# A change to a kernel

A Trainium2 kernel in Tile for eight cores. Each change is traced through the code before it is run; then its result is given, and at the end why.

## The inputs

From the reference program:

~~~python
kernel_name = 'mk_decoder_preln_d1_seqx_r4_ddf99a'
~~~

The reference program's inputs, by name, type and shape, before any split over the cores:

~~~text
x: bfloat16 [16, 256, 256]
ctx_1024: bfloat16 [16, 256, 256]
L0_attn_w_qkv: bfloat16 [256, 768]
L0_attn_w_out: bfloat16 [256, 256]
L0_xattn_igate_kernel: bfloat16 [768, 4]
L0_xattn_igate_bias: bfloat16 [4]
L0_xattn_fgate_kernel: bfloat16 [768, 4]
L0_xattn_fgate_bias: bfloat16 [4]
L0_xattn_outnorm_scale: bfloat16 [256]
L0_ffn_centroids: bfloat16 [16, 256]
L0_ffn_expert_biases: bfloat16 [16]
L0_ffn_Wr: bfloat16 [16, 256, 256]
L0_ffn_br: bfloat16 [16, 256]
L0_ffn_Ws: bfloat16 [2, 256, 256]
L0_ffn_bs: bfloat16 [2, 256]
~~~

## The kernel

This version passes the check below. Parts that the changes do not touch are left out, as marked.

~~~python
import ml_dtypes
import numpy as np
import concourse.bass as bass
import concourse.tile as tile
from concourse import mybir
F32 = mybir.dt.float32
BF16 = mybir.dt.bfloat16
ALU = mybir.AluOpType
ACT = mybir.ActivationFunctionType
# ... lines 10 to 15 stand in the diff
        "x": (core, None, None),
        "ctx_1024": (core, None, None),
        "L0_ffn_Wr": (core, None, None),
    }
def _tables():
    inv = (1.0 / np.float32(10000.0) ** (np.arange(0, 16, 2, dtype=np.float32) / np.float32(16))).astype(np.float32)
    freqs = np.outer(np.arange(256, dtype=np.float32), inv).astype(np.float32)
    ct = np.repeat(np.cos(freqs), 2, axis=1)
    st = np.repeat(np.sin(freqs), 2, axis=1)
    st[:, 0::2] *= -1.0
# ... lines 26 to 38 stand in the diff
    ca = np.concatenate([ident, perm], axis=1).astype(ml_dtypes.bfloat16)
    cb = np.concatenate([mnat, mnat, mtr, mtr, cenb, ntri, -np.ones((128, 128)), hcol], axis=1).astype(ml_dtypes.bfloat16)
    return cs.astype(np.float32), nid, ca, cb
def kernel(tc, ins, outs):
# ... lines 43 to 50 left out
    V, S, G, T = nc.vector, nc.scalar, nc.gpsimd, nc.tensor
    cs_np, nid_np, ca_np, cb_np = _tables()
    d_cs = nc.inline_tensor(cs_np, name="c_cs")
    d_nid = nc.inline_tensor(nid_np, name="c_nid")
# ... lines 55 to 65 stand in the diff
        wq_sb = C.tile([P, 2, 768], BF16, name="wq_sb")
        nc.scalar.dma_start(out=wq_sb[:], in_=wqkv.rearrange("(c p) n -> p c n", p=P))
        ca = C.tile([P, 256], BF16, name="ca")
        nc.sync.dma_start(out=ca[:], in_=d_ca[:])
        S.preload_act_table_set("natural_log_exp_and_others")
        cst = C.tile([P, 256], F32, name="cst")
        nc.sync.dma_start(out=cst[:], in_=d_cs[:])
        nc.sync.dma_start(out=x_sb[:, 2:4, :], in_=xv[:, 2:4, :])
        wr_sb = C.tile([P, 2, 2, 256], BF16, name="wr_sb")
# ... lines 75 to 86 stand in the diff
        gbrow = C.tile([1, 8], BF16, name="gbrow")
        nc.sync.dma_start(out=gbrow[:, 0:4], in_=bfg.rearrange("(o h) -> o h", o=1))
        nc.sync.dma_start(out=gbrow[:, 4:8], in_=big_.rearrange("(o h) -> o h", o=1))
# ... lines 90 to 99 left out
        bss = C.tile([2, 256], BF16, name="bss")
        nc.sync.dma_start(out=bss[:], in_=bs[:, :])
# ... lines 102 to 108 stand in the diff
        one_c = C.tile([P, 1], F32, name="one_c")
        V.memset(one_c[:], 1.0)
        ones_row = C.tile([1, 256], BF16, name="ones_row")
# ... lines 112 to 134 stand in the diff
            pw = mm_tile([P, 512])
            for _ in range(n):
                T.matmul(pw[:, 0:cols], lhsT=junk[:, 0:128], rhs=junk[:, 0:cols], start=True, stop=True)
        g4s, ngs = [], []
        for t in range(4):
            g4 = C.tile([P, 4, 32], BF16, name=f"g4{t}")
            G.memset(g4[:].rearrange("p b c -> p (b c)").bitcast(F32), 0.0)
            g4s.append(g4)
        m2f = []
        for t in range(4):
            m = C.tile([P, 8], F32, name=f"m2f{t}")
            G.memset(m[:], 3.0e38)
            m2f.append(m)
        def rstd_of(src_tiles, n, tag):
            mv = W.tile([P, n, 2], F32, name=f"mv{tag}", tag=f"mv{tag}")
            sts = []
            for s in src_tiles:
                st = W.tile([P, 6], F32, name="bnst", tag="bnst", bufs=4)
# ... lines 153 to 163 left out
        def wprep(e):
            pt = tr_tile([P, 2, 256])
            for dc in range(2):
                for oc in range(2):
                    T.transpose(pt[:, dc, oc * 128 : oc * 128 + 128], wr_sb[:, e, oc, dc * 128 : dc * 128 + 128], ident)
            V.tensor_copy(out=wrt_my[:, e, :, :], in_=pt[:])
            if e == 0:
                return
            with tc.collective(replica_groups=[list(range(8))], shared_outs=[wrt[:]], sems=1) as cc:
                (recv,) = cc.sems
                inc = cc.remote_dma_broadcast_einops(
                    wrt[:], wrt_my[:].rearrange("p e c o -> p (e c o)"), remote_sem=recv, repeat="R p f -> S p R f"
                )
                cc.wait_inc(recv, inc, acquire=[wrt[:]])
        wpad = C.tile([P, 2, 32, 32], BF16, name="wpad")
        wqh = wq_sb[:, :, 0:512].rearrange("p c (h d) -> p c h d", d=16)
        def pad_weights(hs, copy):
            copy(out=wpad[:, :, hs, 0:16], in_=wqh[:, :, hs, :])
            for r in range(2):
                copy(out=wpad[:, :, hs, 16 + r : 32 : 2], in_=wqh[:, :, hs, 1 - r : 16 : 2])
        xnT = C.tile([P, 2, 512], BF16, name="xnT")
        kT = C.tile([P, 2, 4, 256], BF16, name="kT")
        qT1 = C.tile([P, 2, 4, 256], BF16, name="qT1")
        x1 = C.tile([P, 4, 256], F32, name="x1")
        x2 = C.tile([P, 4, 256], F32, name="x2")
        oscb = C.tile([P, 256], BF16, name="oscb")
        ctxT = C.tile([P, 2, 512], BF16, name="ctxT")
        wsT = C.tile([P, 2, 256], BF16, name="wsT")
        cenT = C.tile([P, 2, 16], BF16, name="cenT")
        wg8 = C.tile([P, 4, 8], BF16, name="wg8")
        def front_stats(b):
            return rstd_of([x_sb[:, t, :] for t in (2 * b, 2 * b + 1)], 2, "a")
        def normed(src, b, mv_rs):
            mv, rs = mv_rs
            xns = []
            for i in range(2):
                xn = W.tile([P, 256], BF16, name="xn", tag="xn", bufs=4)
# ... lines 201 to 212 stand in the diff
            gs = slice(2 * g2, 2 * g2 + 2)
            hb, dst = ((0, qcss[b][:, gs, :]), (16, kT[:, b, gs, :]))[side]
            pp = mm_tile([P, 2, 256])
            for k in range(2):
                h0 = hb + 8 * g2 + 4 * k
                for c in range(2):
                    T.matmul(
                        pp[:, k, :],
                        lhsT=wpad[:, c, h0 : h0 + 4, :].rearrange("p h d -> p (h d)"),
                        rhs=xnT[:, c, b * 256 : b * 256 + 256],
                        start=c == 0,
# ... lines 224 to 234 stand in the diff
                t = 2 * b + i
                for c in range(2):
                    T.matmul(pv[:, i, :], lhsT=xnT[:, c, t * 128 : t * 128 + 128], rhs=wq_sb[:, c, 512:768], start=c == 0, stop=c == 1)
            for i in range(2):
                S.copy(out=vaug[:, b, :, i, :, 0:16], in_=pv[:, i, :].rearrange("p (g h d) -> p g h d", g=4, h=4))
# ... lines 240 to 245 stand in the diff
                T.matmul(ps[:, jj, 0:256], lhsT=kT[r, b, g, 0:128], rhs=qT1[r, b, g, :], start=True, stop=True)
                T.matmul(ps[:, jj, 256:384], lhsT=kT[r, b, g, 128:256], rhs=qT1[r, b, g, 128:256], start=True, stop=True)
            return ps
        def probs(ps):
            pT = W.tile([P, 2, 512], BF16, name="pT", tag="pT", bufs=4)
            S.activation(out=pT[:, :, 0:384], in_=ps[:, :, 0:384], func=ACT.Exp, scale=0.25)
            dg = pT[:].rearrange("p j (a m) -> p j a m", a=2)[:, :, :, 0:128]
            G.affine_select(out=dg, in_=dg, pattern=[[0, 2], [0, 2], [1, 128]], compare_op=ALU.is_ge, fill=0.0, base=0, channel_multiplier=-1)
            return pT
        ria = C.tile([P, 2, 2, 16], F32, name="ria")
        on = C.tile([P, 2, 2, 2, 2, 64], BF16, name="on")
        oaccs = {}
        def pv_step(b, s_, pT):
            if s_ % 4 == 0:
                oaccs[b] = mm_tile([P, 2, 2, 4, 17])
            oacc = oaccs[b]
            g, jp = divmod(s_, 2)
            g2 = g % 2
# ... lines 264 to 268 left out
            if s_ % 4 == 3:
                ov = oacc[:].rearrange("p i g h d -> p (i g h) d")
# ... lines 271 to 279 left out
        def out_tr(b, i, copy):
            pt = tr_tile([P, 2, 128])
            for c in range(2):
                T.transpose(pt[:, c, :], on[:, b, c, i].rearrange("p g f -> p (g f)"), ident)
            oTs[b, i] = W.tile([P, 2, 128], BF16, name="oT", tag="oT", bufs=4)
            copy(out=oTs[b, i][:], in_=pt[:])
        def out_proj(b, i):
            t = 2 * b + i
            pa = mm_tile([P, 256])
# ... lines 289 to 315 stand in the diff
                    V.tensor_reduce(out=nm[:, 0:1], in_=sn[:, 0:128], axis=AX.X, op=ALU.max, negate=True)
                    V.tensor_reduce(out=nm[:, 1:2], in_=sn[:, 128:384], axis=AX.X, op=ALU.max, negate=True)
                    V.tensor_scalar(out=nm[:], in0=nm[:], scalar1=0.25, scalar2=None, op0=ALU.mult)
                    pb = W.tile([P, 384], BF16, name="pb", tag="pb", bufs=1)
                    S.activation(out=pb[:, 0:128], in_=sn[:, 0:128], func=ACT.Exp, scale=0.25, bias=nm[:, 0:1])
                    S.activation(out=pb[:, 128:384], in_=sn[:, 128:384], func=ACT.Exp, scale=0.25, bias=nm[:, 1:2])
                    pt = tr_tile([P, 384])
                    for k in range(3):
                        T.transpose(pt[:, 128 * k : 128 * k + 128], pb[:, 128 * k : 128 * k + 128], ident)
                    pT = W.tile([P, 384], BF16, name="pTr", tag="pTr", bufs=1)
                    V.tensor_copy(out=pT[:], in_=pt[:])
                    v0, v1 = va[:, 0, h, :], va[:, 1, h, :]
# ... lines 328 to 352 stand in the diff
            for k in range(2):
                T.transpose(pm[:, k, :], mx[:, k : k + 1], ident)
            m2 = W.tile([1, 2], F32, name="m2", tag="m2")
            V.tensor_reduce(out=m2[:, 0:1], in_=pm[:, 0, :], axis=AX.X, op=ALU.max)
            V.tensor_reduce(out=m2[:, 1:2], in_=pm[:, 1, :], axis=AX.X, op=ALU.min)
            lo = W.tile([1, 1], F32, name="lo", tag="lo")
            V.tensor_scalar(out=lo[:], in0=m2[:, 1:2], scalar1=1e-25, scalar2=None, op0=ALU.is_lt)
            fl = W.tile([1, 1], mybir.dt.int32, name="fl", tag="fl")
            V.scalar_tensor_tensor(out=fl[:], in0=m2[:, 0:1], scalar=1e15, in1=lo[:], op0=ALU.is_gt, op1=ALU.max)
            return fl
        def prep_ctxT(b):
            pt = tr_tile([P, 2, 256])
            for i in range(2):
                for c in range(2):
                    T.transpose(pt[:, c, i * 128 : i * 128 + 128], ctx_sb[:, 2 * b + i, c * 128 : c * 128 + 128], ident)
            V.tensor_copy(out=ctxT[:, :, b * 256 : b * 256 + 256], in_=pt[:])
        def prep_vc(b, copy):
            pv = mm_tile([P, 2, 256])
            for i in range(2):
                for c in range(2):
                    tk = slice((2 * b + i) * 128, (2 * b + i) * 128 + 128)
                    T.matmul(pv[:, i, c * 128 : c * 128 + 128], lhsT=ctxT[:, c, tk], rhs=cenb, start=True, stop=True)
            copy(out=vc[:, 2 * b : 2 * b + 2, :, :], in_=pv[:].rearrange("p i (h d) -> p i h d", d=64))
        def prep_gw():
# ... lines 377 to 385 stand in the diff
            po = mm_tile([P, 256])
            T.matmul(po[:], lhsT=ones_row[:, 0:128], rhs=osc_row[:], start=True, stop=True)
            V.tensor_copy(out=oscb[:], in_=po[:])
            pt = tr_tile([P, 2, 256])
            for dc in range(2):
                for oc in range(2):
                    T.transpose(pt[:, dc, oc * 128 : oc * 128 + 128], wsm[:, oc, dc * 128 : dc * 128 + 128], ident)
            V.tensor_scalar(out=wsT[:], in0=pt[:], scalar1=0.5, scalar2=None, op0=ALU.mult)
            pt = tr_tile([P, 2, 16])
            for c in range(2):
                T.transpose(pt[:, c, :], cen_sb[:, c * 128 : c * 128 + 128], ident[0:16, 0:16])
            V.tensor_copy(out=cenT[:], in_=pt[:])
# ... lines 398 to 476 stand in the diff
            o = b * 256
            qT = qTs[b]
            r = slice(64 * (h % 2), 64 * (h % 2) + 64)
            hp = h // 2
            pk = PB.tile([P, 384], F32, name="pk", tag="h", bufs=4)
            T.matmul(pk[:, 0:256], lhsT=ctxT[r, hp, o : o + 128], rhs=qT[r, hp, :], start=True, stop=True)
            T.matmul(pk[:, 256:384], lhsT=ctxT[r, hp, o + 128 : o + 256], rhs=qT[r, hp, 128:256], start=True, stop=True)
# ... lines 484 to 496 stand in the diff
            V.tensor_tensor(out=cm[:], in0=qks[:, hb, :], in1=D[:, 0:384], op=ALU.mult)
            return cm
        def values(b, h, cm):
            t0, t1_ = 2 * b, 2 * b + 1
# ... lines 501 to 507 stand in the diff
            T.matmul(cv[:, 1, h, :], lhsT=cm[:, 256:384], rhs=vc[:, t1_, h, :], start=False, stop=True)
            T.matmul(dn[:, 1, h : h + 1], lhsT=cm[:, 128:256], rhs=ones_col[:], start=True, stop=False)
            T.matmul(dn[:, 1, h : h + 1], lhsT=cm[:, 256:384], rhs=ones_col[:], start=False, stop=True)
# ... lines 511 to 524 stand in the diff
            V.reciprocal(out=r[:], in_=den[:])
            for i in range(2):
                V.tensor_reduce(out=ss[:, i], in_=sq[:, i], axis=AX.X, op=ALU.add)
            V.tensor_tensor(out=ss[:], in0=ss[:], in1=r[:], op=ALU.mult)
            V.tensor_tensor(out=ss[:], in0=ss[:], in1=r[:], op=ALU.mult)
            S.activation(out=ss[:], in_=ss[:], func=ACT.Ln, scale=1.0 / 64, bias=eps[:])
            S.activation(out=ss[:], in_=ss[:], func=ACT.Exp, scale=-0.5)
            V.tensor_tensor(out=r[:], in0=r[:], in1=ss[:], op=ALU.mult)
            nm = W.tile([P, 2, 4, 64], BF16, name="nm", tag="nm")
            for i, t in enumerate(Ts):
                V.tensor_tensor(out=nm[:, i], in0=cv[:, i], in1=r[:, i].unsqueeze(2).to_broadcast([P, 4, 64]), op=ALU.mult)
                nv = nm[:, i].rearrange("p h d -> p (h d)")
                V.tensor_tensor(out=nv, in0=nv, in1=oscb[:], op=ALU.mult)
                V.tensor_tensor(out=x2[:, t, :], in0=nv, in1=x1[:, t, :], op=ALU.add)
# ... lines 539 to 541 left out
        def moe_u(t):
            mv, rs = rstd_of([x2[:, t, :]], 1, "c")
            ub = W.tile([P, 256], BF16, name="ub", tag="ub")
            V.tensor_scalar(out=ub[:], in0=x2[:, t, :], scalar1=mv[:, 0, 0:1], scalar2=rs[:], op0=ALU.subtract, op1=ALU.mult)
            s1 = W.tile([P, 2], F32, name="s1", tag="s1")
            G.tensor_scalar(out=s1[:, 0:1], in0=rs[:], scalar1=1.0, scalar2=None, op0=ALU.add)
            G.tensor_tensor(out=s1[:, 1:2], in0=rs[:], in1=mv[:, 0, 0:1], op=ALU.mult)
            xu = W.tile([P, 256], F32, name="xu", tag="xu")
            G.tensor_scalar(out=xu[:], in0=x2[:, t, :], scalar1=s1[:, 0:1], scalar2=s1[:, 1:2], op0=ALU.mult, op1=ALU.subtract)
            pt = tr_tile([P, 2, 128])
            for c in range(2):
                T.transpose(pt[:, c, :], ub[:, c * 128 : c * 128 + 128], ident)
            uT = W.tile([P, 2, 128], BF16, name="uT", tag="uT")
            S.copy(out=uT[:], in_=pt[:])
            ms[t] = [uT, xu]
        def moe_route(t):
            uT, _ = ms[t]
            g4 = g4s[t]
            pr = mm_tile([P, 16])
# ... lines 561 to 615 left out
        def moe_out(t):
            xu, po = ms[t][1], ms[t][3]
            V.tensor_tensor(out=osb[:, t, :], in0=po[:], in1=xu[:], op=ALU.add)
        def gather(t):
            with tc.collective(replica_groups=[list(range(8))], shared_outs=[oall[:, t]], sems=1) as cc:
                (recv,) = cc.sems
                inc = cc.remote_dma_broadcast_einops(oall[:, t], osb[:, t, :], remote_sem=recv, repeat="R p f -> S p R f")
                cc.wait_inc(recv, inc, acquire=[oall[:, t]])
            b, i = divmod(t, 2)
# ... lines 625 to 669 stand in the diff
                for k, sb in enumerate(steps):
                    pTs.append(probs(pend[k]))
                    if k + 2 < 16:
                        pend.append(scores(PA, *steps[k + 2]))
                    if k > 0:
# ... lines 675 to 718 stand in the diff
                    moe_gu(PB, 0, k)
                moe_base(0)
# ... lines 721 to 723 left out
                for t in range(4):
                    if t + 1 < 4:
                        moe_gu(PB, t + 1, 0)
                        moe_gu(PB, t + 1, 1)
# ... lines 728 to 744 left out
~~~

## The check

Each version is built for the chip and then run in the instruction-level simulator with its race detector on. The run must end, and the outputs must be finite and agree with the reference within bounds. A version can fail by a data race, a semaphore race, a deadlock, NaN or inf, wrong values, a read of memory that it has not written, or a refusal by the build. The simulator fills memory that was never written with NaN and refuses most reads of bytes that still belong to an earlier tile. Tile gives a tile its slot at its first write; tiles of one tag take their slots in the order in which the code first writes them, while other ready work may be reordered; a deadlock over slots is found when the kernel is built.

## Change 1, to the kernel above

~~~diff
--- before.py
+++ after.py
@@ -10,6 +10,7 @@
 AX = mybir.AxisListType
 P = 128
 BIG = 1.0e30
+WARM_S = 2
 def input_shard_spec():
     core = ("core_a", "core_b", "hbm")
     return {
@@ -26,13 +27,13 @@
     cs = np.tile(np.concatenate([ct.T, st.T], axis=0), (4, 1))
     i = np.arange(128)
     ntri = np.where(i[:, None] <= i[None, :], -1.0, 0.0)
-    nid = -np.eye(8, dtype=np.float32)
+    nid = -np.eye(4, dtype=np.float32)
     ident = np.eye(128, dtype=np.float32)
     perm = ((i[:, None] // 32 == i[None, :] // 32) & (i[:, None] % 16 == i[None, :] % 16)).astype(np.float32)
     mnat = np.where(i[None, :] <= i[:, None], 0.0, -BIG)
     mtr = np.where(i[None, :] >= i[:, None], 0.0, -BIG)
-    hcol = np.zeros((128, 8), np.float32)
-    for h in range(8):
+    hcol = np.zeros((128, 4), np.float32)
+    for h in range(4):
         for j in range(2):
             hcol[32 * j + h, h] = 1.0
     cenb = ident - (i[:, None] // 64 == i[None, :] // 64) / 64.0
@@ -55,11 +56,19 @@
     d_ca = nc.inline_tensor(ca_np, name="c_ca")
     d_cb = nc.inline_tensor(cb_np, name="c_cb")
     with tc.sbuf_pool(name="cst", bufs=1) as C, tc.sbuf_pool(name="wk", bufs=2) as W, tc.psum_pool(name="ps", bufs=4) as PS:
-        bank = [PS, "g"]
+        fixed = {}
+        def view(ap, shape):
+            n = int(np.prod(shape[1:]))
+            ap = ap[:, 0:n]
+            return ap if len(shape) == 2 else ap.rearrange("p (a f) -> p a f", a=shape[1])
         def tr_tile(shape, dt=BF16):
-            return bank[0].tile(shape, dt, name="tr", tag=bank[1], bufs=4)
+            if "tr" in fixed:
+                return view(fixed["tr"], shape)
+            return PS.tile(shape, dt, name="tr", tag="g", bufs=4)
         def mm_tile(shape):
-            return bank[0].tile(shape, F32, name="mm", tag=bank[1], bufs=4)
+            if "mm" in fixed:
+                return view(fixed["mm"], shape)
+            return PS.tile(shape, F32, name="mm", tag="g", bufs=4)
         x_sb = C.tile([P, 4, 256], BF16, name="x_sb")
         xv = x.rearrange("b (t p) d -> p (b t) d", p=P)
         nc.sync.dma_start(out=x_sb[:, 0:2, :], in_=xv[:, 0:2, :])
@@ -75,12 +84,12 @@
         nc.sync.dma_start(out=wr_sb[:], in_=Wr.rearrange("e (c p) d -> p e c d", p=P))
         ctx_sb = C.tile([P, 4, 256], BF16, name="ctx_sb")
         nc.sync.dma_start(out=ctx_sb[:], in_=ctx.rearrange("b (t p) d -> p (b t) d", p=P))
-        cb = C.tile([P, 904], BF16, name="cb")
+        cb = C.tile([P, 900], BF16, name="cb")
         nc.sync.dma_start(out=cb[:], in_=d_cb[:])
         wo_sb = C.tile([P, 2, 256], BF16, name="wo_sb")
         nc.sync.dma_start(out=wo_sb[:], in_=wout.rearrange("(c p) n -> p c n", p=P))
-        nid8 = C.tile([8, 8], F32, name="nid8")
-        nc.sync.dma_start(out=nid8[:], in_=d_nid[:])
+        nid4 = C.tile([4, 4], F32, name="nid4")
+        nc.sync.dma_start(out=nid4[:], in_=d_nid[:])
         wg_sb = C.tile([P, 6, 2, 4], BF16, name="wg_sb")
         nc.sync.dma_start(out=wg_sb[:, :, 0, :], in_=wfg.rearrange("(c p) n -> p c n", p=P))
         nc.sync.dma_start(out=wg_sb[:, :, 1, :], in_=wig.rearrange("(c p) n -> p c n", p=P))
@@ -102,7 +111,7 @@
         ident, perm = ca[:, 0:128], ca[:, 128:256]
         mnat2 = cb[:, 0:256].rearrange("p (a m) -> p a m", a=2)
         mtr2 = cb[:, 256:512].rearrange("p (a m) -> p a m", a=2)
-        cenb, hcol = cb[:, 512:640], cb[:, 896:904]
+        cenb, hcol = cb[:, 512:640], cb[:, 896:900]
         ntri2, ntri, nones = cb[:, 640:896], cb[:, 640:768], cb[:, 768:896]
         eps = C.tile([P, 1], F32, name="eps")
         V.memset(eps[:], 1e-5)
@@ -112,23 +121,19 @@
         G.memset(ones_row[:], 1.0)
         half_row = C.tile([2, 128], BF16, name="half_row")
         G.memset(half_row[:], 0.5)
-        onesf = C.tile([8, 256], F32, name="onesf")
+        onesf = C.tile([4, 256], F32, name="onesf")
         G.memset(onesf[:], 1.0)
         vaug = C.tile([P, 2, 4, 2, 4, 17], BF16, name="vaug")
         G.memset(vaug[:].rearrange("p b g i h d -> p (b g i h) d")[:, :, 16:17], 1.0)
         vc = C.tile([P, 4, 4, 64], BF16, name="vc")
         ones_col = C.tile([P, 1], BF16, name="ones_col")
         V.memset(ones_col[:], 1.0)
-        mr = C.tile([P, 256], BF16, name="mr")
-        G.memset(mr[:].bitcast(F32), 0.0)
-        lfh = C.tile([P, 2, 20], BF16, name="lfh")
-        G.memset(lfh[:].rearrange("p a b -> p (a b)").bitcast(F32), 0.0)
-        lfl = C.tile([P, 2, 20], BF16, name="lfl")
-        G.memset(lfl[:].rearrange("p a b -> p (a b)").bitcast(F32), 0.0)
-        wgi = C.tile([P, 4, 2, 8], BF16, name="wgi")
-        G.memset(wgi[:].rearrange("p a b c -> p (a b c)").bitcast(F32), 0.0)
-        gbi = C.tile([1, 2, 8], BF16, name="gbi")
-        G.memset(gbi[:].rearrange("p a b -> p (a b)").bitcast(F32), 0.0)
+        mrs = []
+        for b in range(2):
+            mr = C.tile([P, 256], BF16, name=f"mr{b}")
+            G.memset(mr[:].bitcast(F32), 0.0)
+            mrs.append(mr)
+        gb2 = C.tile([1, 2, 8], BF16, name="gb2")
         junk = C.tile([P, 512], BF16, name="junk")
         V.memset(junk[:].bitcast(F32), 0.0)
         def warm(n, cols=512):
@@ -201,12 +206,12 @@
                 V.tensor_scalar(out=xn[:], in0=src[:, 2 * b + i, :], scalar1=mv[:, i, 0:1], scalar2=rs[:, i : i + 1], op0=ALU.subtract, op1=ALU.mult)
                 xns.append(xn)
             return xns
-        def front_tr(b, xns):
+        def front_tr(b, xns, copy):
             pt = tr_tile([P, 2, 256])
             for i in range(2):
                 for c in range(2):
                     T.transpose(pt[:, c, i * 128 : i * 128 + 128], xns[i][:, c * 128 : c * 128 + 128], ident)
-            S.copy(out=xnT[:, :, b * 256 : b * 256 + 256], in_=pt[:])
+            copy(out=xnT[:, :, b * 256 : b * 256 + 256], in_=pt[:])
         qcss = [C.tile([P, 4, 256], BF16, name=f"qcs{b}") for b in range(2)]
         def front_qk(b, g2, side):
             csb = cst[:].unsqueeze(1).to_broadcast([P, 2, 256])
@@ -224,11 +229,11 @@
                         stop=c == 1,
                     )
             V.tensor_tensor(out=dst, in0=pp[:], in1=csb, op=ALU.mult)
-        def front_perm(b, g2):
+        def front_perm(b, g2, copy):
             pr = mm_tile([P, 2, 256])
             for k in range(2):
                 T.matmul(pr[:, k, :], lhsT=perm, rhs=qcss[b][:, 2 * g2 + k, :], start=True, stop=True)
-            S.copy(out=qT1[:, b, 2 * g2 : 2 * g2 + 2, :], in_=pr[:])
+            copy(out=qT1[:, b, 2 * g2 : 2 * g2 + 2, :], in_=pr[:])
         def front_v(b):
             pv = mm_tile([P, 2, 256])
             for i in range(2):
@@ -240,6 +245,8 @@
         def scores(PA, b, s_):
             g, jp = divmod(s_, 2)
             ps = PA.tile([P, 2, 512], F32, name="sc", tag="sc", bufs=2)
+            for jj in range(WARM_S):
+                T.matmul(ps[:, jj, 384:512], lhsT=junk[:, 0:128], rhs=junk[:, 0:128], start=True, stop=True)
             for jj in range(2):
                 j = 2 * jp + jj
                 r = slice(32 * j, 32 * j + 32)
@@ -289,27 +296,28 @@
             for c in range(2):
                 T.matmul(pa[:], lhsT=oTs[b, i][:, c, :], rhs=wo_sb[:, c, :], start=c == 0, stop=c == 1)
             V.tensor_tensor(out=x1[:, t, :], in0=pa[:], in1=x_sb[:, t, :], op=ALU.add)
-        def redo():
+        def redo(b):
             kf = kT[:].rearrange("p b g t -> p (b g t)")
             qf = qT1[:].rearrange("p b g t -> p (b g t)")
             vf = vaug[:].rearrange("p b g i h d -> p (b g i h d)")
-            onr = W.tile([P, 2, 2, 2, 2, 64], BF16, name="onr", tag="onr", bufs=1)
-            of = onr[:].rearrange("p b c g i f -> p (b c g i f)")
-            with tc.For_i(0, 8, 1) as bg:
+            onr = W.tile([P, 2, 2, 2, 64], BF16, name="onr", tag="onr", bufs=1)
+            of = onr[:].rearrange("p c g i f -> p (c g i f)")
+            with tc.For_i(0, 4, 1) as ig:
                 qc = W.tile([P, 256], BF16, name="qc", tag="qc", bufs=1)
-                V.tensor_copy(out=qc[:], in_=qf[:, bass.ds(bg * 256, 256)])
+                V.tensor_copy(out=qc[:], in_=qf[:, bass.ds(ig * 256 + b * 1024, 256)])
                 kc = W.tile([P, 256], BF16, name="kc", tag="kc", bufs=1)
-                V.tensor_copy(out=kc[:], in_=kf[:, bass.ds(bg * 256, 256)])
+                V.tensor_copy(out=kc[:], in_=kf[:, bass.ds(ig * 256 + b * 1024, 256)])
                 va = W.tile([P, 2, 4, 17], BF16, name="va", tag="va", bufs=1)
-                V.tensor_copy(out=va[:].rearrange("p i h d -> p (i h d)"), in_=vf[:, bass.ds(bg * 136, 136)])
-                oacc = mm_tile([P, 2, 4, 17])
+                V.tensor_copy(out=va[:].rearrange("p i h d -> p (i h d)"), in_=vf[:, bass.ds(ig * 136 + b * 544, 136)])
+                bk = mm_tile([P, 512])
+                oacc = bk[:, 256:392].rearrange("p (i h d) -> p i h d", i=2, h=4)
                 for h in range(4):
                     r = slice(32 * h, 32 * h + 32)
-                    pn = mm_tile([P, 384])
-                    T.matmul(pn[:, 0:128], lhsT=qc[r, 0:128], rhs=kc[r, 0:128], start=True, stop=True)
-                    T.matmul(pn[:, 128:384], lhsT=qc[r, 128:256], rhs=kc[r, :], start=True, stop=True)
                     sn = W.tile([P, 512], F32, name="sn", tag="sn", bufs=1)
-                    V.tensor_copy(out=sn[:, 0:384], in_=pn[:])
+                    T.matmul(bk[:, 0:128], lhsT=qc[r, 0:128], rhs=kc[r, 0:128], start=True, stop=True)
+                    V.tensor_copy(out=sn[:, 0:128], in_=bk[:, 0:128])
+                    T.matmul(bk[:, 0:256], lhsT=qc[r, 128:256], rhs=kc[r, :], start=True, stop=True)
+                    V.tensor_copy(out=sn[:, 128:384], in_=bk[:, 0:256])
                     dg = sn[:].rearrange("p (a m) -> p a m", a=2)[:, :, 0:128]
                     G.affine_select(out=dg, in_=dg, pattern=[[0, 2], [-1, 128]], compare_op=ALU.is_ge, fill=-BIG, base=0, channel_multiplier=1)
                     nm = W.tile([P, 2], F32, name="nmr", tag="nmr", bufs=1)
@@ -328,25 +336,31 @@
                     T.matmul(oacc[:, 0, h, :], lhsT=pT[:, 0:128], rhs=v0, start=True, stop=True)
                     T.matmul(oacc[:, 1, h, :], lhsT=pT[:, 128:256], rhs=v0, start=True, stop=False)
                     T.matmul(oacc[:, 1, h, :], lhsT=pT[:, 256:384], rhs=v1, start=False, stop=True)
-                ov = oacc[:].rearrange("p i h d -> p (i h) d")
+                ov = oacc.rearrange("p i h d -> p (i h) d")
                 ri = W.tile([P, 8], F32, name="rir", tag="rir", bufs=1)
                 V.reciprocal(out=ri[:], in_=ov[:, :, 16])
                 V.tensor_tensor(
-                    out=of[:, bass.ds(bg * 128, 128)].rearrange("p (h d) -> p h d", d=16),
+                    out=of[:, bass.ds(ig * 128, 128)].rearrange("p (h d) -> p h d", d=16),
                     in0=ov[:, :, 0:16],
                     in1=ri[:].unsqueeze(2).to_broadcast([P, 8, 16]),
                     op=ALU.mult,
                 )
-            for b in range(2):
-                for c in range(2):
-                    V.tensor_copy(out=on[:, b, c], in_=onr[:, b, c].rearrange("p g i f -> p i g f"))
-                for i in range(2):
-                    out_tr(b, i, V.tensor_copy)
-                    out_proj(b, i)
-                mlstm_tr(b, normed(x1, b, mlstm_stats(b)))
-        def unsafe_flag():
+            for c in range(2):
+                V.tensor_copy(out=on[:, b, c], in_=onr[:, c].rearrange("p g i f -> p i g f"))
+            for i in range(2):
+                out_tr(b, i, V.tensor_copy)
+                out_proj(b, i)
+            mlstm_tr(b, normed(x1, b, mlstm_stats(b)))
+        def redo_if_unsafe(b, fl):
+            flag = nc.values_load(fl[0:1, 0:1], skip_runtime_bounds_check_because="the flag is a comparison result, 0 or 1")
+            with tc.If(flag != 0, preferred_fallthrough_block=False):
+                fixed["mm"] = PS.tile([P, 512], F32, name="mm", tag="g", bufs=4)
+                fixed["tr"] = PS.tile([P, 512], BF16, name="tr", tag="g", bufs=4)
+                redo(b)
+                fixed.clear()
+        def unsafe_flag(b):
             mx = W.tile([P, 2], BF16, name="mx", tag="mx")
-            rr = ria[:].rearrange("p b c h -> p (b c h)")
+            rr = ria[:, b].rearrange("p c h -> p (c h)")
             V.tensor_reduce(out=mx[:, 0:1], in_=rr, axis=AX.X, op=ALU.max)
             V.tensor_reduce(out=mx[:, 1:2], in_=rr, axis=AX.X, op=ALU.min)
             pm = tr_tile([1, 2, 128])
@@ -377,9 +391,7 @@
             wgv = wg_sb[:].rearrange("p c g h -> p c (g h)")
             G.tensor_scalar(out=wg8[:, 0:2], in0=wgv[:, 0:2], scalar1=8.0, scalar2=None, op0=ALU.mult)
             G.tensor_tensor(out=wg8[:, 2:4], in0=wgv[:, 2:4], in1=wgv[:, 4:6], op=ALU.add)
-            for b in range(2):
-                G.tensor_copy(out=wgi[:, :, b, 4 * b : 4 * b + 4], in_=wg8[:, :, 4:8])
-                G.tensor_copy(out=gbi[:, b, 4 * b : 4 * b + 4], in_=gbrow[:, 4:8])
+            G.tensor_copy(out=gb2[:], in_=gbrow[:].unsqueeze(1).to_broadcast([1, 2, 8]))
             G.tensor_tensor(out=wsm[:], in0=ws_sb[:, 0], in1=ws_sb[:, 1], op=ALU.add)
         wsm = C.tile([P, 2, 256], BF16, name="wsm")
         def prep_b():
@@ -398,79 +410,80 @@
         qTs = [C.tile([P, 2, 256], BF16, name=f"mq{b}") for b in range(2)]
         def mlstm_stats(b):
             return rstd_of([x1[:, t, :] for t in (2 * b, 2 * b + 1)], 2, "b")
-        def mlstm_tr(b, xns):
+        def mlstm_tr(b, xns, dve=False):
             pt = tr_tile([P, 2, 256])
             for i in range(2):
                 for c in range(2):
                     T.transpose(pt[:, c, i * 128 : i * 128 + 128], xns[i][:, c * 128 : c * 128 + 128], ident)
-            S.mul(out=qTs[b][:], in_=pt[:], mul=0.125)
+            if dve:
+                V.tensor_scalar(out=qTs[b][:], in0=pt[:], scalar1=0.125, scalar2=None, op0=ALU.mult)
+            else:
+                S.mul(out=qTs[b][:], in_=pt[:], mul=0.125)
         gt = {}
-        def gates_ctx():
-            bk = mm_tile([P, 512])
-            pf = gt["pf"] = bk[:, 256:288].rearrange("p (t k) -> p t k", t=4)
-            prow = gt["prow"] = bk[0:8, 0:256]
-            for t in range(4):
-                T.matmul(pf[:, t, :], lhsT=ones_row[:, 0:128], rhs=gbrow[:], start=t == 0, stop=False, skip_group_check=True)
-                for c in range(2):
-                    T.matmul(pf[:, t, :], lhsT=ctxT[:, c, t * 128 : t * 128 + 128], rhs=wg8[:, 2 + c, :], start=False, stop=False, skip_group_check=True)
-            for b in range(2):
-                T.matmul(prow, lhsT=gbi[:, b, :], rhs=ones_row[:], start=False, stop=False, skip_group_check=True)
-                for c in range(2):
-                    T.matmul(prow, lhsT=wgi[:, 2 + c, b, :], rhs=ctxT[:, c, b * 256 : b * 256 + 256], start=False, stop=False, skip_group_check=True)
-        def gates():
-            pf, prow = gt["pf"], gt["prow"]
-            for t in range(4):
-                b, i = divmod(t, 2)
-                for c in range(2):
-                    T.matmul(pf[:, t, :], lhsT=qTs[b][:, c, i * 128 : i * 128 + 128], rhs=wg8[:, c, :], start=False, stop=c == 1, skip_group_check=True)
-            for b in range(2):
-                for c in range(2):
-                    T.matmul(prow, lhsT=wgi[:, c, b, :], rhs=qTs[b][:, c, :], start=False, stop=False, skip_group_check=True)
-            lf = W.tile([P, 4, 4], F32, name="lf", tag="lf", bufs=1)
-            ex = W.tile([P, 4, 4], F32, name="ex", tag="ex", bufs=1)
+        def gates_ctx(PB, b):
+            o = b * 256
+            pf = PB.tile([P, 2, 8], F32, name="pf", tag="h", bufs=4)
+            prow = PB.tile([4, 256], F32, name="prow", tag="h", bufs=4)
+            T.matmul(pf[:].rearrange("p i k -> p (i k)"), lhsT=ones_row[:, 0:128], rhs=gb2[:].rearrange("p i k -> p (i k)"), start=True, stop=False, skip_group_check=True)
+            for i in range(2):
+                for c in range(2):
+                    T.matmul(pf[:, i, :], lhsT=ctxT[:, c, o + i * 128 : o + i * 128 + 128], rhs=wg8[:, 2 + c, :], start=False, stop=False, skip_group_check=True)
+            T.matmul(prow[:], lhsT=gbrow[:, 4:8], rhs=ones_row[:], start=True, stop=False, skip_group_check=True)
+            for c in range(2):
+                T.matmul(prow[:], lhsT=wg8[:, 2 + c, 4:8], rhs=ctxT[:, c, o : o + 256], start=False, stop=False, skip_group_check=True)
+            gt["pf", b], gt["prow", b] = pf, prow
+        def gates_q(b):
+            pf, prow = gt["pf", b], gt["prow", b]
+            qT = qTs[b]
+            for i in range(2):
+                for c in range(2):
+                    T.matmul(pf[:, i, :], lhsT=qT[:, c, i * 128 : i * 128 + 128], rhs=wg8[:, c, :], start=False, stop=c == 1, skip_group_check=True)
+            for c in range(2):
+                T.matmul(prow[:], lhsT=wg8[:, c, 4:8], rhs=qT[:, c, :], start=False, stop=False, skip_group_check=True)
+            lf = W.tile([P, 2, 4], F32, name="lf", tag="lf")
+            ex = W.tile([P, 2, 4], F32, name="ex", tag="ex")
             fp = pf[:, :, 0:4]
             S.activation(out=ex[:], in_=fp, func=ACT.Abs)
             S.activation(out=ex[:], in_=ex[:], func=ACT.Exp, scale=-1.0)
             S.activation(out=ex[:], in_=ex[:], func=ACT.Ln, bias=one_c[:])
             V.scalar_tensor_tensor(out=lf[:], in0=fp, scalar=0.0, in1=ex[:], op0=ALU.min, op1=ALU.subtract)
-            def padded(tl):
-                return tl[:, :, 0:16].rearrange("p b (i h) -> p b i h", i=2)[:, :, :, 0:4]
-            lfv = lf[:].rearrange("p (b i) h -> p b i h", b=2)
-            V.tensor_copy(out=padded(lfh), in_=lfv)
-            ai = W.tile([P, 4, 4], F32, name="ai", tag="ai", bufs=1)
-            V.tensor_tensor(out=padded(lfl), in0=lfv, in1=padded(lfh), op=ALU.subtract)
+            lfh = W.tile([P, 2, 4], BF16, name="lfh", tag="lfh")
+            lfl = W.tile([P, 2, 4], BF16, name="lfl", tag="lfl")
+            V.tensor_copy(out=lfh[:], in_=lf[:])
+            V.tensor_tensor(out=lfl[:], in0=lf[:], in1=lfh[:], op=ALU.subtract)
+            ai = W.tile([P, 2, 4], F32, name="ai", tag="ai")
             V.tensor_copy(out=ai[:], in_=pf[:, :, 4:8])
-            for tl in (lfh, lfl):
-                fl = tl[:].rearrange("p a b -> p (a b)")
-                for b in range(2):
-                    T.matmul(prow, lhsT=fl[:, 16 * b : 16 * b + 8], rhs=ntri2, start=False, stop=False, skip_group_check=True)
-                    T.matmul(prow[:, 128:256], lhsT=fl[:, 16 * b + 8 : 16 * b + 16], rhs=ntri, start=False, stop=tl is lfl and b == 1, skip_group_check=True)
-            M = W.tile([8, 256], F32, name="M", tag="M", bufs=1)
-            V.tensor_tensor_scan(out=M[:], data0=onesf[:], data1=prow, initial=-3.0e38, op0=ALU.mult, op1=ALU.max)
-            pcs = mm_tile([P, 3, 2, 8])
-            gt["dn"] = pcs
-            def cs_mm(dst, i, first, last):
+            gt["lf", b], gt["ai", b] = (lfh, lfl), ai
+        def gates_cs(b):
+            prow, lfs = gt["prow", b], gt["lf", b]
+            mr = mrs[b]
+            for tl in lfs:
+                T.matmul(prow[:], lhsT=tl[:, 0, :], rhs=ntri2, start=False, stop=False, skip_group_check=True)
+                T.matmul(prow[:, 128:256], lhsT=tl[:, 1, :], rhs=ntri, start=False, stop=tl is lfs[1], skip_group_check=True)
+            M = W.tile([4, 256], F32, name="M", tag="M")
+            V.tensor_tensor_scan(out=M[:], data0=onesf[:], data1=prow[:], initial=-3.0e38, op0=ALU.mult, op1=ALU.max)
+            V.tensor_scalar(out=mr[0:4], in0=M[:], scalar1=-1.0, scalar2=None, op0=ALU.mult)
+            V.scalar_tensor_tensor(out=mr[32:36], in0=M[:], scalar=-1.0, in1=mr[0:4], op0=ALU.mult, op1=ALU.subtract)
+            pcs = mm_tile([P, 3, 2, 4])
+            def cs_mm(dst, i, last):
                 todo = [(ntri, 0)] if i == 0 else [(nones, 0), (ntri, 1)]
-                todo = [(w, padded(tl)[:, :, ii, :]) for tl in (lfh, lfl) for w, ii in todo]
+                todo = [(w, tl[:, ii, :]) for tl in lfs for w, ii in todo]
                 for k, (w, rhs) in enumerate(todo):
-                    T.matmul(dst, lhsT=w, rhs=rhs, start=first and k == 0, stop=last and k == len(todo) - 1, skip_group_check=True)
-            for i in range(2):
-                cs_mm(pcs[:, 0, i, :], i, True, True)
-            for i in range(2):
-                cs_mm(pcs[:, 1, i, :], i, True, False)
-                T.matmul(pcs[:, 1, i, :], lhsT=M[:, i * 128 : i * 128 + 128], rhs=nid8[:], start=False, stop=True, skip_group_check=True)
-            V.tensor_scalar(out=mr[0:8], in0=M[:], scalar1=-1.0, scalar2=None, op0=ALU.mult)
-            V.scalar_tensor_tensor(out=mr[32:40], in0=M[:], scalar=-1.0, in1=mr[0:8], op0=ALU.mult, op1=ALU.subtract)
-            at = W.tile([P, 2, 8], F32, name="at", tag="at", bufs=1)
-            V.tensor_tensor(
-                out=at[:].rearrange("p i (b h) -> p i b h", b=2),
-                in0=ai[:].rearrange("p (b i) h -> p i b h", b=2),
-                in1=pcs[:, 0].rearrange("p i (b h) -> p i b h", b=2),
-                op=ALU.add,
-            )
-            et = W.tile([P, 2, 8], F32, name="et", tag="et", bufs=1)
+                    T.matmul(dst, lhsT=w, rhs=rhs, start=k == 0, stop=last and k == len(todo) - 1, skip_group_check=True)
+            for i in range(2):
+                cs_mm(pcs[:, 0, i, :], i, True)
+            at = W.tile([P, 2, 4], F32, name="at", tag="at")
+            V.tensor_tensor(out=at[:], in0=gt["ai", b][:], in1=pcs[:, 0], op=ALU.add)
+            gt["pcs", b], gt["at", b], gt["M", b] = pcs, at, M
+            gt["cs_mm", b] = cs_mm
+        def gates_e(b):
+            pcs, M = gt["pcs", b], gt["M", b]
+            for i in range(2):
+                gt["cs_mm", b](pcs[:, 1, i, :], i, False)
+                T.matmul(pcs[:, 1, i, :], lhsT=M[:, i * 128 : i * 128 + 128], rhs=nid4[:], start=False, stop=True, skip_group_check=True)
+            et = W.tile([P, 2, 4], F32, name="et", tag="et")
             S.activation(out=et[:], in_=pcs[:, 1], func=ACT.Exp)
-            gt["at"], gt["et"] = at, et
+            gt["et", b] = et
         cvs = {}
         qks = C.tile([P, 8, 384], BF16, name="qks")
         def qk_raw(PB, b, h, copy):
@@ -484,13 +497,13 @@
             copy(out=qks[:, 4 * b + h, :], in_=pk[:])
         def decay(PB, b, h):
             hb = 4 * b + h
-            at = gt["at"]
+            at, mr = gt["at", b], mrs[b]
             pd = PB.tile([P, 384], F32, name="pd", tag="h", bufs=4)
-            T.matmul(pd[:, 0:256], lhsT=hcol[:, hb : hb + 1].to_broadcast([P, 128]), rhs=mr[:], start=True, stop=True)
-            T.matmul(pd[:, 256:384], lhsT=hcol[:, hb : hb + 1].to_broadcast([P, 128]), rhs=mr[:, 128:256], start=True, stop=True)
+            T.matmul(pd[:, 0:256], lhsT=hcol[:, h : h + 1].to_broadcast([P, 128]), rhs=mr[:], start=True, stop=True)
+            T.matmul(pd[:, 256:384], lhsT=hcol[:, h : h + 1].to_broadcast([P, 128]), rhs=mr[:, 128:256], start=True, stop=True)
             D = W.tile([P, 512], BF16, name="D", tag="D", bufs=4)
-            S.activation(out=D[:, 0:256], in_=pd[:, 0:256], func=ACT.Exp, bias=at[:, 0, hb : hb + 1])
-            S.activation(out=D[:, 256:384], in_=pd[:, 256:384], func=ACT.Exp, bias=at[:, 1, hb : hb + 1])
+            S.activation(out=D[:, 0:256], in_=pd[:, 0:256], func=ACT.Exp, bias=at[:, 0, h : h + 1])
+            S.activation(out=D[:, 256:384], in_=pd[:, 256:384], func=ACT.Exp, bias=at[:, 1, h : h + 1])
             dg = D[:].rearrange("p (a m) -> p a m", a=2)[:, :, 0:128]
             G.affine_select(out=dg, in_=dg, pattern=[[0, 2], [1, 128]], compare_op=ALU.is_ge, fill=0.0, base=0, channel_multiplier=-1)
             cm = W.tile([P, 384], BF16, name="cm", tag="cm", bufs=4)
@@ -501,7 +514,7 @@
             if h == 0:
                 cvs[b] = mm_tile([P, 2, 4, 64])
             cv = cvs[b]
-            dn = gt["dn"][:, 2, b, :].rearrange("p (i h) -> p i h", i=2)
+            dn = gt["pcs", b][:, 2]
             T.matmul(cv[:, 0, h, :], lhsT=cm[:, 0:128], rhs=vc[:, t0, h, :], start=True, stop=True)
             T.matmul(dn[:, 0, h : h + 1], lhsT=cm[:, 0:128], rhs=ones_col[:], start=True, stop=True)
             T.matmul(cv[:, 1, h, :], lhsT=cm[:, 128:256], rhs=vc[:, t0, h, :], start=True, stop=False)
@@ -511,14 +524,14 @@
         def mlstm_out(b):
             Ts = (2 * b, 2 * b + 1)
             cv = cvs[b]
-            et = gt["et"]
-            dn = gt["dn"][:, 2, b, :].rearrange("p (i h) -> p i h", i=2)
+            et = gt["et", b]
+            dn = gt["pcs", b][:, 2]
             sq = W.tile([P, 2, 4, 64], F32, name="sq", tag="sq")
             ss = W.tile([P, 2, 4], F32, name="ss", tag="ss")
             for i in range(2):
                 S.activation(out=sq[:, i], in_=cv[:, i], func=ACT.Square)
             den = W.tile([P, 2, 4], F32, name="den", tag="den")
-            V.scalar_tensor_tensor(out=den[:], in0=dn, scalar=-1.0, in1=et[:, :, 4 * b : 4 * b + 4], op0=ALU.mult, op1=ALU.max)
+            V.scalar_tensor_tensor(out=den[:], in0=dn, scalar=-1.0, in1=et[:], op0=ALU.mult, op1=ALU.max)
             V.tensor_tensor(out=den[:], in0=den[:], in1=dn, op=ALU.max)
             V.tensor_scalar(out=den[:], in0=den[:], scalar1=1e-6, scalar2=None, op0=ALU.add)
             r = W.tile([P, 2, 4], F32, name="r", tag="r")
@@ -625,45 +638,46 @@
             ov = out.rearrange("(r b) (t p) d -> t b p r d", b=2, p=P)
             nc.sync.dma_start(out=ov[i, b], in_=oall[:, t])
         PE, DVE = mybir.EngineType.PE, mybir.EngineType.DVE
+        VC = V.tensor_copy
         with tc.manual_schedule(engines={PE, DVE}):
             warm(10)
             st0 = front_stats(0)
-            pad_weights(slice(0, 16), V.tensor_copy)
+            pad_weights(slice(0, 16), VC)
             xn0 = normed(x_sb, 0, st0)
-            front_tr(0, xn0)
-            pad_weights(slice(16, 32), V.tensor_copy)
+            front_tr(0, xn0, S.copy)
+            pad_weights(slice(16, 32), VC)
             warm(3)
             st1 = front_stats(1)
             front_qk(0, 0, 0)
             front_qk(0, 0, 1)
             front_qk(0, 1, 0)
             xn1 = normed(x_sb, 1, st1)
-            front_perm(0, 0)
+            front_perm(0, 0, S.copy)
             front_qk(0, 1, 1)
             front_v(0)
-            front_tr(1, xn1)
-            front_perm(0, 1)
+            front_tr(1, xn1, VC)
+            front_perm(0, 1, S.copy)
         prep_gw()
         steps = [(b, s_) for b in range(2) for s_ in range(8)]
+        st = {}
         with tc.manual_schedule(engines={PE}):
             with tc.psum_pool(name="psa", bufs=2) as PA:
-                st = {}
                 extra = {
                     0: [lambda: front_qk(1, 0, 0)],
                     1: [lambda: front_qk(1, 0, 1)],
                     2: [lambda: front_v(1)],
                     3: [lambda: front_qk(1, 1, 0)],
                     4: [lambda: front_qk(1, 1, 1)],
-                    5: [lambda: front_perm(1, 0)],
-                    6: [lambda: front_perm(1, 1)],
+                    5: [lambda: front_perm(1, 0, VC)],
+                    6: [lambda: front_perm(1, 1, VC)],
                     7: [lambda: prep_ctxT(0)],
                     8: [lambda: prep_ctxT(1)],
-                    9: [lambda: out_tr(0, 0, V.tensor_copy), lambda: out_tr(0, 1, V.tensor_copy)],
-                    10: [lambda: out_proj(0, 0), lambda: out_proj(0, 1), lambda: st.update(x=normed(x1, 0, mlstm_stats(0)))],
+                    9: [lambda: out_tr(0, 0, VC), lambda: out_tr(0, 1, VC)],
+                    10: [lambda: out_proj(0, 0), lambda: out_proj(0, 1), lambda: st.update(x0=normed(x1, 0, mlstm_stats(0)))],
                     11: [lambda: wprep(0)],
-                    12: [lambda: wprep(1)],
-                    13: [lambda: prep_vc(0, V.tensor_copy)],
-                    14: [lambda: prep_vc(1, V.tensor_copy)],
+                    12: [lambda: st.update(f0=unsafe_flag(0))],
+                    13: [lambda: wprep(1)],
+                    14: [lambda: mlstm_tr(0, st["x0"], True), lambda: redo_if_unsafe(0, st["f0"])],
                 }
                 pend = [scores(PA, *steps[0]), scores(PA, *steps[1])]
                 pTs = []
@@ -675,44 +689,57 @@
                         pv_step(*steps[k - 1], pTs[k - 1])
                     for f in extra.get(k, ()):
                         f()
-                gates_ctx()
                 pv_step(*steps[15], pTs[15])
             with tc.psum_pool(name="psb", bufs=4) as PB:
-                mlstm_tr(0, st["x"])
+                gates_ctx(PB, 0)
+                gates_q(0)
                 out_tr(1, 0, S.copy)
                 out_tr(1, 1, S.copy)
                 qk_raw(PB, 0, 0, S.copy)
                 out_proj(1, 0)
                 out_proj(1, 1)
-                xq = normed(x1, 1, mlstm_stats(1))
-                for h in range(1, 4):
-                    qk_raw(PB, 0, h, S.copy)
+                x1q = normed(x1, 1, mlstm_stats(1))
+                gates_cs(0)
+                qk_raw(PB, 0, 1, S.copy)
+                fl1 = unsafe_flag(1)
+                prep_vc(0, S.copy)
+                gates_e(0)
+                cms = {}
+                cms[0, 0] = decay(PB, 0, 0)
+                cms[0, 1] = decay(PB, 0, 1)
+                qk_raw(PB, 0, 2, VC)
+                qk_raw(PB, 0, 3, VC)
+                mlstm_tr(1, x1q)
+                redo_if_unsafe(1, fl1)
+                gates_ctx(PB, 1)
+                cms[0, 2] = decay(PB, 0, 2)
+                values(0, 0, cms[0, 0])
+                gates_q(1)
+                cms[0, 3] = decay(PB, 0, 3)
+                values(0, 1, cms[0, 1])
+                qk_raw(PB, 1, 0, VC)
+                values(0, 2, cms[0, 2])
+                qk_raw(PB, 1, 1, VC)
                 prep_b()
-                fl = unsafe_flag()
-                mlstm_tr(1, xq)
-                flag = nc.values_load(fl[0:1, 0:1], skip_runtime_bounds_check_because="the flag is a comparison result, 0 or 1")
-                with tc.If(flag != 0, preferred_fallthrough_block=False):
-                    bank[:] = [PB, "h"]
-                    redo()
-                    for h in range(4):
-                        qk_raw(PB, 0, h, S.copy)
-                    bank[:] = [PS, "g"]
-                with tc.manual_schedule(engines={DVE}):
-                    gates()
-                for h in range(4):
-                    qk_raw(PB, 1, h, S.copy)
-                heads = [(b, h) for b in range(2) for h in range(4)]
-                cms = [decay(PB, *heads[0]), decay(PB, *heads[1]), decay(PB, *heads[2])]
-                for k, bh in enumerate(heads):
-                    if k + 3 < 8:
-                        cms.append(decay(PB, *heads[k + 3]))
-                    values(*bh, cms[k])
-                    if k == 3:
-                        mlstm_out(0)
-                for t in (0, 1):
-                    moe_u(t)
-                for t in (0, 1):
-                    moe_route(t)
+                values(0, 3, cms[0, 3])
+                mlstm_out(0)
+                gates_cs(1)
+                qk_raw(PB, 1, 2, VC)
+                qk_raw(PB, 1, 3, VC)
+                prep_vc(1, S.copy)
+                gates_e(1)
+                cms[1, 0] = decay(PB, 1, 0)
+                cms[1, 1] = decay(PB, 1, 1)
+                moe_u(0)
+                moe_u(1)
+                cms[1, 2] = decay(PB, 1, 2)
+                values(1, 0, cms[1, 0])
+                moe_route(0)
+                cms[1, 3] = decay(PB, 1, 3)
+                values(1, 1, cms[1, 1])
+                moe_route(1)
+                values(1, 2, cms[1, 2])
+                values(1, 3, cms[1, 3])
                 mlstm_out(1)
                 moe_gT(0)
                 for k in range(4):
~~~

### Trace

1. Hunks in order.
 - `WARM_S = 2`; `nid` becomes 4x4; `hcol` 128x4.
 - `bank` is replaced by `fixed`/`view`; tags `g` and `h` stay.
 - `cb` 904 to 900 columns; `nid4`; `onesf` [4,256]; two `mr` tiles; `gb2`; `lfh/lfl/wgi/gbi` leave `C`.
 - `front_tr`, `front_perm` take `copy`.
 - `scores` gains two matmuls into `ps[:, jj, 384:512]`.
 - `redo(b)` does one batch, with scores and `oacc` in one bank `bk`; `redo_if_unsafe`, `unsafe_flag(b)`.
 - `gates` splits into `gates_ctx/q/cs/e` per batch; `pf`, `prow` in tag `h`, `pcs` in `g`.
 - `decay`, `values`, `mlstm_out` index by batch.
 - The schedule is rewritten; `prep_vc` moves into the PB part.

2. Constants. `cb` holds 4x128 + 128 + 128 + 128 = 896, plus 4 is 900, and `hcol` is `cb[:, 896:900]`. `hcol[32*j+h, h]` for h 0..3 picks rows h and 32+h, which are `mr[0:4]` and `mr[32:36]`. The other rows of each `mr` are zeroed by `G.memset(mr[:].bitcast(F32), 0.0)`, so no NaN enters the K=128 matmul. `nid4` is [4,4] and multiplies `M` [4,128] on K=4. Shapes agree.

3. Added matmuls in `scores`. Could `start=True` on 384:512 harm the scores? It precedes them, and each score matmul has `start=True` on its own columns. A later `start` clears bits, not data (the Trainium skill's PSUM page), so 0:256 survives the matmul on 256:384. `probs` reads only 0:384. `junk` is zeroed. The skill's warning concerns different row tiles writing one bank at once. The warm matmul spans all 128 rows, including those the 32-row score matmul then uses, so the two share array cells rather than sitting beside each other. The skill's TensorE page also has matmuls start and complete in program order. The score matmuls of jj 0 and 1 go to different banks, as before. No fault follows, though this is the less familiar pairing.

4. `gates_ctx`/`gates_q`. Are the written bits right? `pf` first gets `gb2` over all 16 columns with `start=True`; every later matmul has `start=False` and adds. `prow` has a bank of its own, starting with the bias row over all 256 columns. `gb2` comes from `gbrow` broadcast over two copies, and its [f,i] order matches `wg8`, whose columns 4:8 feed `prow`. `gates_q` weights `wg8[:, 0:2]` carry 8.0 against the 0.125 in `qTs`. `gb2` and `wg8` are written by `prep_gw`, called before the PB part.

5. `gates_cs`. `ntri2` is `cb[:, 640:896]`, ntri beside nones, so batch token half 0 contributes cumulatively to columns 0:128 and wholly to 128:256; half 1 adds ntri in 128:256. The scan then gives M over four heads. `mr[32:36]` starts at partition 32 while both inputs start at 0: two SBUF inputs share a quadrant. `pcs[:, 0, i]` runs start to stop for i=0, then i=1, so no open group is cleared. `gates_e` does `pcs[:, 1, i]` the same way, closed by the `nid4` matmul. `values` then writes `pcs[:, 2]`, after `gates_e` of that batch in PE order. In `values`, `cv` and `dn` are different banks and each group closes before the next start in its bank. The ACT and DVE reads of `pcs` beside PE writes share a bank, and bank-level dependencies order them.

6. Slots of tag `h`, four. `pf0`, `prow0`, `pk(0,0)` make three; `pf0` goes after `ai`, `prow0` after the scan in `gates_cs(0)`. Later `pf1`, `prow1` are live while `pd(0,2)`, `pd(0,3)`, `pk(1,0)`, `pk(1,1)` rotate through at least two slots, each freed by its own copy or activation. `gates_cs(1)` frees `prow1` without any later `h` tile. No cycle.

7. Slots of tag `g`, four. At k=14 `oaccs[1]` holds one; the `If` adds `fixed["mm"]` and `fixed["tr"]`: three, plus the short `mlstm_tr` tile. At `redo_if_unsafe(1)` `pcs0` holds one. `cv0` is first written later, in `values(0, 0, ...)`. With `pcs0` and `cv0` held, `prep_b` rotates in two. `mlstm_out(0)` releases both before `pcs1` and `cv1`; `moe_route` then has two left. PS takes four banks and PA two tiles of two banks, so eight in total; PB, opened after PA closes, takes four.

8. `redo`. `bk` is 512 fp32 columns; `oacc` takes 256:392, scores 0:256. Does the score `start` of head h+1 hurt `oacc`? It clears bits only, and head h's groups are closed. The 128-column score is copied to `sn[:, 0:128]` before the 256-column one overwrites it, a tracked write-after-read. Indices: ig=3, b=1 gives 3*256+1024 = 1792, +256 = 2048, the end; `vf`: 3*136+544 = 952, +136 = 1088, the end; `onr`: 3*128+128 = 512, its size. `tr` views reach 512 columns at most.

9. Does `redo(0)` come before its readers? It rewrites `x1[:, 0:2]` and `qTs[0]` at k=14; `gates_q(0)` and `qk_raw(PB, 0, ...)` are in the PB part. `redo(1)` precedes `gates_ctx(PB, 1)`, `gates_q(1)` and every `qk_raw(PB, 1, ...)`. `unsafe_flag(0)` at k=12 follows `pv_step` of step 7 at k=8; flag 1 follows `pv_step(*steps[15], ...)`. The lines that write `ria` are left out.

10. Moved producers. `prep_vc(0)` precedes `values(0, 0)`, and `prep_vc(1)` precedes `values(1, 0)`. `prep_b` writes `oscb` before `mlstm_out(0)`. `moe_u(0)` and `moe_u(1)` read `x2` after `mlstm_out(0)`. `cm` and `D` have four buffers: the four `cms[0, *]` are the most alive at once, and `values(0, *)` frees them before `cms[1, 0]`. The per-batch gate tiles have two buffers for two batches.

11. In the first block DVE is also in written order. `front_tr(1, xn1, VC)` comes after `normed` and `front_qk(0, 1, 1)` on DVE, while PE's `front_perm(0, 1)` needs only products already made. No wait circle.

12. Weighing. No traced place yields a fault. The riskiest new accesses are the warm matmuls in the score banks, closed by the `start=True` of each score matmul and the 0:384 read, and the `If` in the middle of the attention loop, closed by its two `g` tiles beside one held `oacc`. The forecast is a pass, with residual doubt over the builder's handling of that earlier `If`.

Verdict before the run: it passes the check (chance of passing: 77 in 100).

### Result

The version passed the check.

## Why change 1 passed

A near version deadlocked:

~~~text
concourse.bass_interp.DeadlockException: Deadlock detected!
Tile mm_714 (needed by I-694, BassTileConditionalBlock from kernel.py::347) is waiting for a slot of tag 'g' of pool 'ps' (bufs=4); only 1 of that tag's slots is held (by mm_654), but this control-flow block can't start until as many are free as its body uses.
If the tiles on a line above must be live at the same time, raise bufs= for their tag or give some of them another tag.
Core 0, ins I-858, InstMatmult from kernel.py::264 deadlocked waiting for instruction I-694, BassTileConditionalBlock from kernel.py::347 to start in instruction I-858
[cut]
~~~

From that version to this one:

~~~diff
--- before.py
+++ after.py
@@ -57,7 +57,16 @@
     d_cb = nc.inline_tensor(cb_np, name="c_cb")
     with tc.sbuf_pool(name="cst", bufs=1) as C, tc.sbuf_pool(name="wk", bufs=2) as W, tc.psum_pool(name="ps", bufs=4) as PS:
+        fixed = {}
+        def view(ap, shape):
+            n = int(np.prod(shape[1:]))
+            ap = ap[:, 0:n]
+            return ap if len(shape) == 2 else ap.rearrange("p (a f) -> p a f", a=shape[1])
         def tr_tile(shape, dt=BF16):
+            if "tr" in fixed:
+                return view(fixed["tr"], shape)
             return PS.tile(shape, dt, name="tr", tag="g", bufs=4)
         def mm_tile(shape):
+            if "mm" in fixed:
+                return view(fixed["mm"], shape)
             return PS.tile(shape, F32, name="mm", tag="g", bufs=4)
         x_sb = C.tile([P, 4, 256], BF16, name="x_sb")
@@ -346,5 +355,8 @@
             flag = nc.values_load(fl[0:1, 0:1], skip_runtime_bounds_check_because="the flag is a comparison result, 0 or 1")
             with tc.If(flag != 0, preferred_fallthrough_block=False):
+                fixed["mm"] = PS.tile([P, 512], F32, name="mm", tag="g", bufs=4)
+                fixed["tr"] = PS.tile([P, 512], BF16, name="tr", tag="g", bufs=4)
                 redo(b)
+                fixed.clear()
         def unsafe_flag(b):
             mx = W.tile([P, 2], BF16, name="mx", tag="mx")
~~~

The likeliest break was the conditional block called inside the attention loop, at `lambda: redo_if_unsafe(0, st["f0"])`, while `oaccs[1]` still holds a slot of tag `g`. The message states the deciding rule: the block "can't start until as many are free as its body uses".

In the near version each `mm_tile` and `tr_tile` call in `redo(b)` made a new `g` tile: `bk`, the four `pt` tiles of the heads, then those of `out_tr`, `out_proj` and `mlstm_tr`. The report shows a block that could not start with only `mm_654` held out of `bufs=4`. The body was therefore counted as needing all four slots. `mm_654` is likely `oaccs[1]`. Its later matmuls stand behind the block in the PE order of `tc.manual_schedule(engines={PE})`, so the slot could not come free; I-858, a matmul, waits for I-694.

This version allocates two tiles in the arm, `fixed["mm"]` and `fixed["tr"]`; every helper then returns a `view` of one of them, and `fixed.clear()` ends that. The body uses two slots beside one held, which fits four. Reuse is sound because each result is read before its columns are written again, as in `V.tensor_copy(out=sn[:, 0:128], in_=bk[:, 0:128])`, and `oacc` sits at columns 256 to 391, clear of scores and `out_proj`, which use 0 to 255.

On a chip. No chip run of this version is shown, and a pass in the simulator leaves that open.

The trace in hindsight. The forecast was right. Step 7 decided it: two `g` tiles in the block beside the one `oaccs[1]` holds, four slots in all. It did not state the rule that the block waits for all its body's slots at once, but its count satisfies that rule; step 12 named the block among the riskiest accesses.

Step 8 is incomplete: it covers the score columns and `tr` widths, not that `out_proj` also lands in `fixed["mm"]`; that happens after the loop has read `oacc`.

Step 10 overcounts: `values(0, 0, cms[0, 0])` stands before `decay(PB, 0, 3)` in the PE order, so at most three of the `cms[0, *]` wait at once, and four buffers suffice all the same.

Step 9 says the lines writing `ria` are left out, so its flag order rests partly on them. The result settles the doubt about building the block there. Whether the repair arm ran is not printed.

To carry over. When a conditional block moves into a region with a fixed engine order, count the slots per tag that its whole body uses, helpers included, and check that they fit beside every tile whose release comes after the block.
